# A change to a kernel

A Trainium2 kernel in raw Bass. Each change is traced through the code before it is run; then its result is given, and at the end why.

## The inputs

From the reference program:

~~~python
kernel_name = 'mk_decoder_postln_d1_seqx_r8_5a9664'
~~~

The reference program's inputs, by name, type and shape:

~~~text
x: float32 [64, 64, 128]
ctx_1024: float32 [64, 64, 128]
L0_attn_mask: bool [4, 256]
L0_attn_W_qk: float32 [128, 1024]
L0_attn_W_v: float32 [128, 128]
L0_attn_W_out: float32 [128, 128]
L0_attn_b_out: float32 [128]
L0_attn_conv: float32 [8, 21]
L0_xattn_w_igate: float32 [4, 384]
L0_xattn_b_igate: float32 [4]
L0_xattn_w_fgate: float32 [4, 384]
L0_xattn_b_fgate: float32 [4]
L0_xattn_ln_weight: float32 [128]
L0_ffn_shared_up: float32 [1, 128, 512]
L0_ffn_shared_down: float32 [1, 512, 128]
L0_ffn_routed_up: float32 [8, 128, 512]
L0_ffn_routed_down: float32 [8, 512, 128]
L0_ffn_router_w: float32 [128, 8]
~~~

## The kernel

This version passes the check below. Parts that the changes do not touch are left out, as marked.

~~~python
import concourse.bass as bass
from concourse import mybir
from contextlib import ExitStack
F32 = mybir.dt.float32
F32R = mybir.dt.float32r
BF16 = mybir.dt.bfloat16
I32 = mybir.dt.int32
ALU = mybir.AluOpType
ACT = mybir.ActivationFunctionType
AX = mybir.AxisListType
P = 128
B, S, D = 64, 64, 128
NT = B * S // P
GT = 4
NG = NT // GT
W = GT * P
H, DQ = 8, 64
DV = D // H
MAXPOS = 10
NH, DH = 4, 32
FF, E = 512, 8
FC = FF // P
FILL_TILES = 2 * NT + E
SLOT_TILES = FILL_TILES - 1
EARLY = 24
IN_LOOP = 56
LATE = SLOT_TILES - EARLY
ROW = D + 2
GATE, DEST = D, D + 1
DUMP = 9
REG = B * S + P
NR = NG // 2
RT = 2 * GT
BIG = 1e30
LN_EPS = 1e-5
N_CONST, N_TABLES = 20, 27
class Steps:
    def __init__(self, eng, sem):
        self.eng, self.sem, self.base, self.n = eng, sem, 0, 0
    def __call__(self, ins):
        self.n += 1
        ins.then_inc(self.sem, 1)
        self.eng.wait_ge(self.sem, self.base + self.n)
    def start(self, base):
        self.base, self.n = base, 0
def pause(eng, sem, value, passed):
    eng.wait_ge(sem, value)
    eng.sem_inc(passed, 1)
def spread(ap, shape):
    return ap.unsqueeze(len(shape) - 1).broadcast_to(shape)
def decoder_layer(nc, x, ctx_in, w_qk, w_v, w_out, b_out, conv, w_ig, b_ig, w_fg, b_fg, ln_w,
                  sh_up, sh_down, ro_up, ro_down, router_w, out):
    es = ExitStack()
    def sb(name, shape, dt=F32):
        return es.enter_context(nc.sbuf_tensor(name, shape, dt))
    def sem(name):
        return es.enter_context(nc.semaphore(name))
    pair = es.enter_context(nc.psum_tensor("pair", [P, 2, 512], F32))
    bank = [pair[:, n, :] for n in range(2)]
    bank += [es.enter_context(nc.psum_tensor(f"bank{n}", [P, 512], F32)) for n in range(2, 8)]
    x_tok = x.rearrange("(t a) s d -> (a s) t d", a=2)
    ctx_tok = ctx_in.rearrange("(t a) s d -> (a s) t d", a=2)
    out_tok = out.rearrange("(t a) s d -> (a s) t d", a=2)
    conv_pad = nc.dram_tensor("conv_pad", (H, P), F32, kind="Internal").ap()
    slots = nc.dram_tensor("slots", (E * REG + FILL_TILES * P, ROW), F32, kind="Internal").ap()
    routed = nc.dram_tensor("routed", (2 * B * S + DUMP * P, D), F32, kind="Internal").ap()
    tkr = sb("tkr", [P, NT, ROW])
    tok = tkr[:, :, 0:D]
    x2T = sb("x2T", [P, NT * P])
    wup = sb("wup", [P, E * FF])
    wdn = sb("wdn", [P, E * FC * D])
    sup = sb("sup", [P, FF])
    sdn = sb("sdn", [P, FC, D])
    ident = sb("ident", [P, P])
    identb = sb("identb", [P, P], BF16)
# ... lines 76 to 91 left out
    HR = P // GT
# ... lines 93 to 98 left out
    xT = sb("xT", [P, W])
    zbuf = sb("zbuf", [P, max(H * W, NT * ROW)])
    z = [a[:, 0:H * W].rearrange("p (h w) -> p h w", h=H) for a in (zbuf, wup)]
    tk1 = zbuf[:, 0:NT * ROW].rearrange("p (t r) -> p t r", r=ROW)
    prob = sb("prob", [P, GT, H * S])
    wqk = prob[:, 0:2, :].rearrange("p a b -> p (a b)")
# ... lines 105 to 151 left out
    hrs = sb("hrs", [P, GT * NH])
    mvf = sb("mvf", [P, NT, 2])
    lnf = sb("lnf", [P, NT])
    rstdf = sb("rstdf", [P, NT])
    shift = sb("shift", [P, NT])
    lg = sb("lg", [P, RT, E])
    m8 = sb("m8", [P, RT])
# ... lines 159 to 163 left out
    io_e = sb("io_e", [P, E])
    io_128 = sb("io_128", [1, NT])
    io_full = sb("io_full", [1, NT])
    io_tau = sb("io_tau", [1, LATE])
    io_reg = sb("io_reg", [1, E])
# ... lines 169 to 174 left out
    slotf = sb("slotf", [P, 2, RT])
    slot = sb("slot", [P, 2, NT], I32)
    one8 = sb("one8", [1, E])
    cnt = sb("cnt", [1, E])
    padi = sb("padi", [1, E], I32)
    gt = sb("gt", [1, E, NT])
    ntile = sb("ntile", [1, E])
    ctile = sb("ctile", [1, E])
# ... lines 183 to 189 left out
    texp = sb("texp", [1, LATE])
    texpi = sb("texpi", [1, SLOT_TILES], I32)
    toff = sb("toff", [1, LATE])
    toffi = sb("toffi", [1, SLOT_TILES], I32)
    prefill = x2T[:, 0:DUMP * ROW].rearrange("p (b r) -> p b r", r=ROW)
    shT = [qblk[a][:, :, :, :].rearrange("p n h s -> p (n h s)").rearrange("p (c w) -> p c w", w=W) for a in range(2)]
    NX = 8
# ... lines 197 to 207 left out
    res_ok stat_ok mv_ok lnv_ok rstd_ok x1_ok asteps cs_ok x1T_ps x1T_ok cT_ps cT_ok g_ps
    vc_ps nrm_ok nsq_ok fabs_ok fexp_ok flog_ok igsteps al_ok rh_ok mrow_ok emx_ok floor_ok qblk_ok
    vals_ok dd_ps decay_ok c_ok u_ps h_ok hsq_ok hva_ok hn_ok hln_ok hrs_ok res1_ok mv1_ok lnv1_ok
    rstd1_ok x2_ok bsteps x2T_ps lg_ps lg_ok lmax_ok lexp_ok tokb_ok lnd_ok fl_ps hlw_ok
    tk_ok x2e_ok shift_ok rsteps hotb_ok rank_ps rk_ok slot_ok cnt_ok toff_ok st_pad iota_ok
    pre_ok shu_ps sh_ok shd_ps shk_ps base_ok xr_ps xrT_ok up_ps wst_ok hT_ok y_ps y_ok passed_pool
    passed_dve passed_act passed_pe mv2_ok lnv2_ok rstd2_ok fina_ok find_ok tot_ps st_fin st_out""".split()
    s = {n: sem(n) for n in names}
# ... lines 216 to 219 left out
    def g4(t):
        return bass.ds(t, GT)
    SH_BANK = [0, 1, 7, 3]
    FIN_BANK = [4, 5, 0, 1, 2, 3, 6, 7]
    A_TILES = [(3, g + 1) for g in range(NG - 3)] + [(4, NG - 2), (0, NG - 2), (4, NG - 1)]
    D_TILES = [(1, g + 1) for g in range(NG - 3)] + [(0, NG - 3), (4, NG - 2), (0, NG - 2)]
    def total(t):
        g, k = t // GT, t % GT
        return bank[FIN_BANK[g]][:, k * D:(k + 1) * D]
    def x_bank(g):
        return bank[4 if g == 0 else 0]
    def c_bank(g):
        return bank[5 if g == 0 else 1]
    block = es.enter_context(nc.Block())
    @block.sync
    def _(sp):
        def load_x(g):
            r = slice(g * GT, g * GT + GT)
            if g > 1:
                sp.wait_ge(s["ld_tok"], 16 * (g - 1))
            sp.dma_start(tok[:, r, :], x_tok[:, r, :]).then_inc(s["ld_tok1" if g == 1 else "ld_tok"], 16)
        sp.dma_start(cin[:, :], conv).then_inc(s["ld_conv"], 16)
        load_x(0)
# ... lines 243 to 262 left out
        sp.dma_start(sdn[:, :, :], sh_down[0].rearrange("(c p) h -> p c h", p=P)).then_inc(s["ld_sh"], 16)
        sp.dma_start(wdn[:, :].rearrange("p (e c h) -> p e c h", e=E, c=FC),
                     ro_down.rearrange("e (c p) h -> p e c h", p=P)).then_inc(s["ld_wdn"], 16)
        def context(g):
            if g > 0:
                sp.wait_ge(s["cT_ps"], g)
            sp.dma_start(cs[:, :, :], ctx_tok[:, g * GT:g * GT + GT, :]).then_inc(s["cs_ok"], 16)
        def second_copy(g):
            r = slice(g * GT, g * GT + GT)
            sp.wait_ge(s["x2_ok"], GT * g + GT)
            if g > 0:
                sp.wait_ge(s["tk_ok"], 16 * g)
            sp.dma_start(tk1[:, r, 0:D], tok[:, r, :]).then_inc(s["tk_ok"], 16)
# ... lines 276 to 283 left out
        def load_slots(t, n):
            row = sp.value_load(toffi[0:1, bass.ds(t, 1)], min_val=0, max_val=E * REG + (SLOT_TILES - 1) * P)
            sp.dma_start(xr[n][:, :], slots[bass.ds(row, P), :]).then_inc(ld_xr[n], 16)
        def slot_loop(lo, hi):
            with sp.Fori(lo, hi) as i:
                for n in range(NX):
                    sp.wait_ge(sc_y[n % 4], 16 * (2 * i - 1 + n // 4))
                    load_slots(i * NX + n, n)
# ... lines 292 to 297 left out
        for e in range(E):
            row = sp.value_load(padi[0:1, e:e + 1], min_val=0, max_val=E * REG - P)
            sp.dma_start(slots[bass.ds(row, P), :], slots[E * REG + e * P:E * REG + e * P + P, :]).then_inc(s["st_pad"], 16)
        slot_loop(1, EARLY // NX)
        sp.wait_ge(s["toff_ok"], 2)
        sp.wait_ge(s["st_pad"], 16 * E)
        for b in range(NR // 2, NR):
            sp.wait_ge(scat[b], 16 * 2 * RT)
        slot_loop(EARLY // NX, SLOT_TILES // NX)
        for n in range(SLOT_TILES % NX):
            sp.wait_ge(sc_y[n % 4], 16 * (2 * (SLOT_TILES // NX) - 1 + n // 4))
            load_slots(SLOT_TILES - SLOT_TILES % NX + n, n)
        for n in range(4):
            sp.wait_ge(sc_y[n], 16 * len(range(n, SLOT_TILES, 4)))
        for g in range(NG):
            r = slice(g * GT, g * GT + GT)
            if g >= 2:
                sp.wait_ge(ld_y[max(g - 3, 0)], 32)
            for k, y in enumerate((y0, y1)):
                sp.dma_start(y[:, r, :], routed[k * B * S:(k + 1) * B * S, :].rearrange("(p t) d -> p t d", t=NT)[:, r, :])\
                    .then_inc(ld_y[g], 16)
        for g in range(NG):
# ... lines 320 to 325 left out
    def _(pool):
        st = Steps(pool, s["const_p"])
        def x_lo(g, q):
            pool.wait_ge(s["xhi_ok"], g + 1)
            pool.wait_ge(s["z_ps"], H * g)
            pool.wait_ge(s["xT_ok"], g + 1)
            pool.tensor_tensor(xT_lo[:, :], xTp[q][:, :], xT_hi[:, :], ALU.subtract).then_inc(s["xlo_ok"], 1)
        def bias_in(g):
            r = g4(g * GT) if not isinstance(g, int) else slice(g * GT, g * GT + GT)
            pool.wait_ge(s["ld_attn"], 16 * 3)
            pool.wait_ge(s["xT_ps"], g + 1)
            pool.tensor_tensor(tok[:, r, :], tok[:, r, :], bout[:, :].unsqueeze(1).broadcast_to([P, GT, D]), ALU.add)\
                .then_inc(s["tokb_ok"], 1)
# ... lines 339 to 349 left out
                                  pattern=[[0, NH], [1, S]], channel_multiplier=-1))
        st(pool.memset(trib[:, :], 1.0))
        st(pool.affine_select(out=trib[:, :], in_=trib[:, :], compare_op=ALU.is_gt, fill=0.0, base=0,
                              pattern=[[1, P]], channel_multiplier=-1))
        st(pool.memset(cen[:, :], -1.0 / DH))
        for h in range(NH):
            v = cen[:, h * DH:(h + 1) * DH]
            st(pool.affine_select(out=v, in_=v, compare_op=ALU.is_ge, fill=0.0, base=-h * DH, pattern=[[0, DH]], channel_multiplier=1))
            st(pool.affine_select(out=v, in_=v, compare_op=ALU.is_ge, fill=0.0, base=(h + 1) * DH - 1, pattern=[[0, DH]], channel_multiplier=-1))
        st(pool.tensor_tensor(cen[:, :], cen[:, :], ident[:, :], ALU.add))
        st(pool.iota(io_e[:, :], [[-1, E]], base=E, channel_multiplier=0, allow_small_or_imprecise_dtypes=True))
        st(pool.iota(io_128[:, :], [[P, NT]], base=0, channel_multiplier=0, allow_small_or_imprecise_dtypes=True))
        st(pool.iota(io_reg[:, :], [[REG, E]], base=0, channel_multiplier=0, allow_small_or_imprecise_dtypes=True))
        st(pool.iota(io_full[:, :], [[P, NT]], base=P - 1, channel_multiplier=0, allow_small_or_imprecise_dtypes=True))
        st(pool.iota(io_tau[:, :], [[1, LATE]], base=0, channel_multiplier=0, allow_small_or_imprecise_dtypes=True))
        st(pool.iota(ext[:, :, 0], [[REG, E]], base=0, channel_multiplier=0, allow_small_or_imprecise_dtypes=True))
        st(pool.iota(tkr[:, :, :].bitcast(I32)[:, :, DEST], [[1, NT]], base=0, channel_multiplier=NT))
        bias_in(0)
        x_lo(1, 1)
        bias_in(1)
        st(pool.memset(prefill[:, :, :], 0.0))
        pool.iota(prefill[:, :, :].bitcast(I32)[:, :, DEST], [[P, DUMP]], base=2 * B * S,
                  channel_multiplier=1).then_inc(s["pre_ok"], 1)
        for q in range(2):
            pool.memset(qblk[q][:, :, :, :], 0.0).then_inc(s["qzero_ok"], 1)
        with pool.Fori(1, NG // 2) as i:
            for n in range(2):
                bias_in(2 * i + n)
                x_lo(2 * i + n, n)
        def weighted(g):
            pool.wait_ge(s["h_ok"], 2 * g + 2)
            if g > 0:
                pool.wait_ge(s["res1_ok"], g)
            pool.tensor_tensor(hlw[:, :, :].rearrange("p (k h) d -> p k (h d)", k=GT),
                               hst[g % 2][:, :, :].rearrange("p (k h) d -> p k (h d)", k=GT),
                               lnw[:, :].unsqueeze(1).broadcast_to([P, GT, D]), ALU.mult).then_inc(s["hlw_ok"], 1)
        def scatter(n):
            t, k = n // 2, n % 2
            g = t // GT
            if n % (2 * GT) == 0:
                pool.wait_ge(s["slot_ok"], g // 2 + 1)
                pool.wait_ge(s["tk_ok"], 16 * (g + 1))
            pool.indirect_dma_start(slots, bass.IndirectOffsetOnAxis(ap=slot[:, k, t:t + 1], axis=0),
                                    (tkr, tk1)[k][:, t, :], None).then_inc(scat[g // 2], 16)
        def in_group(g):
            first = 2 * GT * (g - 5)
            pool.wait_ge(s["dd_ps"], GT * g + 1)
            scatter(first)
            pool.wait_ge(s["dd_ps"], GT * g + 2)
            scatter(first + 1)
            pool.wait_ge(s["dd_ps"], GT * g + 3)
            scatter(first + 2)
            pool.wait_ge(s["u_ps"], GT * g + 1)
            scatter(first + 3)
            pool.wait_ge(s["dd_ps"], GT * g + 4)
            scatter(first + 4)
            pool.wait_ge(s["u_ps"], GT * g + 2)
            scatter(first + 5)
            pool.wait_ge(s["lg_ps"], g - 1)
            scatter(first + 6)
            pool.wait_ge(s["u_ps"], GT * g + 4)
            scatter(first + 7)
        def in_shared(g):
            first = 2 * GT * 3 + 2 + 4 * (g - 1)
            pool.wait_ge(s["shu_ps"], FC * g + 2)
            scatter(first)
            pool.wait_ge(s["shu_ps"], FC * g + FC)
            scatter(first + 1)
            pool.wait_ge(s["shk_ps"], 3 * (g - 1) + 2)
            scatter(first + 2)
            pool.wait_ge(s["shd_ps"], g)
            scatter(first + 3)
        pool.wait_ge(s["s_ps"], NT)
        pool.iota(tk1[:, :, :].bitcast(I32)[:, :, DEST], [[1, NT]], base=B * S, channel_multiplier=NT).then_inc(s["iota_ok"], 1)
        pool.wait_ge(s["iota_ok"], 1)
        for g in range(1, NG + 1):
            weighted(g - 1)
            if 5 <= g < NG:
                in_group(g)
        pool.wait_ge(s["x2T_ps"], NG - 1)
        scatter(2 * GT * 3)
        pool.wait_ge(s["lg_ps"], NG - 1)
        scatter(2 * GT * 3 + 1)
        for g in range(1, NG):
            in_shared(g)
        pool.wait_ge(s["shk_ps"], 3 * (NG - 1) + 2)
        scatter(IN_LOOP - 2)
        pool.wait_ge(s["shd_ps"], NG)
        scatter(IN_LOOP - 1)
        def rows_out(t, n):
            pause(pool, s["y_ok"], t + 1, s["passed_pool"])
            pool.indirect_dma_start(routed, bass.IndirectOffsetOnAxis(ap=xr[n][:, :].bitcast(I32)[:, DEST:DEST + 1], axis=0),
                                    yr[n % 4][:, :], None).then_inc(sc_y[n % 4], 16)
        for t in range(2 * NX):
            rows_out(t, t % NX)
            if t % 2 == 0 and IN_LOOP + t // 2 < 2 * NT:
                scatter(IN_LOOP + t // 2)
        with pool.Fori(2, SLOT_TILES // NX) as i:
            for n in range(NX):
                rows_out(NX * i + n, n)
        for n in range(SLOT_TILES % NX):
            rows_out(SLOT_TILES - SLOT_TILES % NX + n, n)
    @block.scalar
    def _(act):
        def x_hi(g, q):
            act.wait_ge(s["xT_ok"], g + 1)
            act.wait_ge(s["z_ps"], H * g)
            act.activation(xT_hi[:, :], xTp[q][:, :], ACT.Copy).then_inc(s["xhi_ok"], 1)
        def x_evac(g, q):
            act.wait_ge(s["xT_ps"], g + 1)
            act.activation(xTp[q][:, :], bank[7][:, :], ACT.Copy).then_inc(s["xT_ok"], 1)
        def z_evac(g, h, q):
            act.wait_ge(s["z_ps"], H * g + h + 1)
            act.activation(z[q][:, h, :], bank[4 + h % 2][:, :], ACT.Copy).then_inc(s["z_ok"], 1)
        def exps(g, k):
            act.wait_ge(s["logit_ok"], GT * g + k + 1)
            act.activation(prob[:, k, :], prob[:, k, :], ACT.Exp).then_inc(s["exp_ok"], 1)
        def pT_evac(g, k):
            act.wait_ge(s["pT_ps"], GT * g + k + 1)
            act.activation(probT[:, :], bank[6][:, :], ACT.Copy).then_inc(s["pT_ok"], 1)
        def oT_evac(g, k):
            act.wait_ge(s["oT_ps"], GT * g + k + 1)
            act.activation(oT[:, :], bank[2 + k % 2][:, 136:136 + P], ACT.Copy).then_inc(s["oT_ok"], 1)
        def rsqrt(mv_sem, need, src, ln_out, ln_sem, r_out, r_sem, count):
            act.wait_ge(mv_sem, need)
            act.activation(ln_out, src, ACT.Ln, bias=eps[:, 0:1]).then_inc(ln_sem, 1)
            act.wait_ge(ln_sem, count)
            act.activation(r_out, ln_out, ACT.Exp, scale=-0.5).then_inc(r_sem, 1)
        def v_evac(g, first):
            act.wait_ge(s["v_ps"], g + 1)
            if not first:
                act.wait_ge(s["av_ps"], GT * g)
            for half in range(2):
                r = slice(half * S, half * S + S)
                act.activation(vblk[r, :, half, 0:DV], bank[7][r, :].rearrange("p (n d) -> p n d", d=DV),
                               ACT.Copy).then_inc(s["v_ok"], 1)
        def turned_x(g):
            act.wait_ge(s["x1T_ps"], g + 1)
            act.activation(xTp[g % 2][:, :], x_bank(g)[:, :], ACT.Copy).then_inc(s["x1T_ok"], 1)
        def turned_ctx(g):
            act.wait_ge(s["cT_ps"], g + 1)
            act.activation(cT[g % 2][:, :], c_bank(g)[:, :], ACT.Copy).then_inc(s["cT_ok"], 1)
        def queries(g, h):
            r = slice(h * DH, (h + 1) * DH)
            act.activation(qblk[g % 2][r, :, h, :], x_bank(g)[r, :].rearrange("p (n s) -> p n s", s=S),
                           ACT.Copy).then_inc(s["qblk_ok"], 1)
        def values(g):
            act.wait_ge(s["vc_ps"], g + 1)
            act.activation(vals[g % 2][:, :, :, 0:DH], c_bank(g)[:, :].rearrange("p (k h d) -> p k h d", k=GT, h=NH),
                           ACT.Copy).then_inc(s["vals_ok"], 1)
        def gates(g):
            act.wait_ge(s["g_ps"], g + 1)
            act.activation(flog[:, :], bank[7][:, 0:P], ACT.Abs, bias=bf[:, 0:1]).then_inc(s["fabs_ok"], 1)
            act.activation(fpre[:, :], bank[7][:, 0:P], ACT.Identity, bias=bf[:, 0:1])
            act.wait_ge(s["fabs_ok"], g + 1)
            act.activation(flog[:, :], flog[:, :], ACT.Exp, scale=-1.0).then_inc(s["fexp_ok"], 1)
            act.wait_ge(s["fexp_ok"], g + 1)
            act.activation(flog[:, :], flog[:, :], ACT.Ln, bias=1.0).then_inc(s["flog_ok"], 1)
        def maxima(g):
            act.wait_ge(s["mrow_ok"], g + 1)
            act.activation(emx[:, :], mrow[:, :], ACT.Exp, scale=-1.0).then_inc(s["emx_ok"], 1)
            for h in range(NH):
                act.activation(rh[g % 2][:, :, h, :], amax[:, :].rearrange("p (a s) -> p a s", a=2), ACT.Identity,
                               scale=row[:, NH + h:NH + h + 1], bias=row[:, h:h + 1]).then_inc(s["rh_ok"], 1)
# ... lines 514 to 558 left out
        def rsqrt_a(g):
            rsqrt(s["mv_ok"], GT * g + GT, mv[:, :, 1], lnv[:, :], s["lnv_ok"], rstd[:, :], s["rstd_ok"], g + 1)
# ... lines 561 to 567 left out
        for w in range(2):
            for e in range(2):
                act.activation(wq_cut[0][:, w, :, e, :], wqk_cut[:, w, :, e, :], ACT.Copy,
                               scale=DQ ** -0.5 if w == 0 else 1.0).then_inc(s["wq_ok"], 1)
        act.wait_ge(s["xlo_ok"], 1)
        x_evac(0, 0)
# ... lines 574 to 579 left out
        group_a(0, 0, True, first=True)
        with act.Fori(0, (NG - 4) // 2) as i:
            for n in range(2):
                group_a(2 * i + 1 + n, 1 - n, True)
# ... lines 584 to 592 left out
        def x2_keep(g):
            act.wait_ge(s["x2T_ps"], g + 1)
            act.activation(x2T[:, g * W:(g + 1) * W], bank[2][:, :], ACT.Copy).then_inc(s["x2e_ok"], 1)
        def probabilities(r):
            act.wait_ge(s["lmax_ok"], r + 1)
            act.activation(lg[:, :, :], lg[:, :, :], ACT.Exp).then_inc(s["lexp_ok"], 1)
        def floors(g):
            act.wait_ge(s["fl_ps"], g + 1)
            act.activation(floor[g % 2][:, :, :], bank[7][:, 2 * P:3 * P].rearrange("p (k r) -> p k r", k=GT)[:, :, 0:NH],
                           ACT.Copy).then_inc(s["floor_ok"], 1)
        def decays(g, k):
            act.wait_ge(s["dd_ps"], GT * g + k + 1)
            act.activation(decay[:, k % 2, :], bank[3 + k % 2][:, 256:512], ACT.Exp).then_inc(s["decay_ok"], 1)
        def heads_of(j):
            return bank[5 + j][:, 0:264].rearrange("p (n d) -> p n d", d=DH + 1)[:, :, 0:DH]
        def heads_keep(g):
            act.wait_ge(s["nrm_ok"], g + 1)
            if g >= 2:
                act.wait_ge(s["hlw_ok"], g - 1)
            for j in range(2):
                act.activation(hst[g % 2][:, 8 * j:8 * j + 8, :], heads_of(j), ACT.Copy).then_inc(s["h_ok"], 1)
        def squares(g):
            for j in range(2):
                act.activation(hsq[:, 8 * j:8 * j + 8, :], heads_of(j), ACT.Square).then_inc(s["hsq_ok"], 1)
            act.activation(nsq[:, :], nrm[:, :, :].rearrange("p k h -> p (k h)"), ACT.Square, scale=LN_EPS ** 0.5,
                           bias=neps[:, 0:1]).then_inc(s["nsq_ok"], 1)
        def rsqrt_h(g):
            act.wait_ge(s["hva_ok"], g + 1)
            act.activation(hln[:, :], hva[:, :], ACT.Ln).then_inc(s["hln_ok"], 1)
            act.wait_ge(s["hln_ok"], g + 1)
            act.activation(hrs[:, :], hln[:, :], ACT.Exp, scale=-0.5).then_inc(s["hrs_ok"], 1)
        def rsqrt_x(g):
            rsqrt(s["mv1_ok"], GT * g + GT, mv[:, :, 1], lnv[:, :], s["lnv1_ok"], rstd[:, :], s["rstd1_ok"], g + 1)
        def group_b(g):
# ... lines 627 to 660 left out
            if g == NG - 1:
                rsqrt_x(g - 1)
            if g >= 3 and g % 2 == 1:
                probabilities((g - 3) // 2)
            if second:
                turned_x(g + 2)
        def x2_high(g):
            if g >= 2:
                act.wait_ge(s["shu_ps"], FC * (g - 1))
            act.wait_ge(s["x2e_ok"], g + 1)
            act.activation(x2_hi[g % 2], x2T[:, g * W:(g + 1) * W], ACT.Copy).then_inc(s["xhi_ok"], 1)
# ... lines 672 to 685 left out
        def shared_gelu(g):
            for c in range(FC):
                act.wait_ge(s["shu_ps"], FC * g + c + 1)
                act.activation(shT[g % 2][:, c, :], bank[SH_BANK[c]][:, :], ACT.Gelu).then_inc(s["sh_ok"], 1)
        x2_keep(NG - 2)
# ... lines 691 to 703 left out
        def gelu(t, n):
            act.wait_ge(s["up_ps"], t + 1)
            act.activation(hT[:, n % 2, :], bank[2 + n % 2][:, :], ACT.Gelu).then_inc(s["hT_ok"], 1)
        with act.Fori(0, SLOT_TILES // 2) as i:
            for n in range(2):
                gelu(2 * i + n, n)
        if SLOT_TILES % 2:
            gelu(SLOT_TILES - 1, 0)
        act.preload_act_table_set("natural_log_exp_and_others")
        def last_rstd(g):
            r = slice(g * GT, g * GT + GT)
            act.wait_ge(s["mv2_ok"], GT * g + GT)
            act.activation(lnf[:, r], mvf[:, r, 1], ACT.Ln, bias=eps[:, 0:1]).then_inc(s["lnv2_ok"], 1)
            act.wait_ge(s["lnv2_ok"], g + 1)
            act.activation(rstdf[:, r], lnf[:, r], ACT.Exp, scale=-0.5).then_inc(s["rstd2_ok"], 1)
        def last_act(g):
            act.wait_ge(s["shift_ok"], min(g + 1, NG - 1))
            for t in range(g * GT, g * GT + A_TILES[g][0]):
                m = act.activation(fin[:, t, :], total(t), ACT.Identity, scale=rstdf[:, t:t + 1], bias=shift[:, t:t + 1])
            m.then_inc(s["fina_ok"], 1)
# ... lines 724 to 730 left out
    def _(pe):
        mm = pe.matmul
        def warm(n):
            for _ in range(n):
                mm(bank[4][:, 0:P], ident[:, :], ident[:, :], start=True, stop=True)
        def x_turn(g):
            if g == 0:
                pe.wait_ge(s["ld_tok"], 16)
            if g == 1:
                pe.wait_ge(s["ld_tok1"], 16)
                pe.wait_ge(s["xT_ok"], 1)
            if g >= 2:
                pe.wait_ge(s["ld_tok"], 16 * g)
                pe.wait_ge(s["v_ok"], 2 * (g - 1))
            for k in range(GT):
                m = pe.transpose(bank[7][:, k * P:(k + 1) * P], tok[:, g * GT + k, :], ident[:, :])
            m.then_inc(s["xT_ps"], 1)
        def z_mm(g, h):
            if h == 0:
                pe.wait_ge(s["xlo_ok"], g + 1)
            if g > 0 or h >= 2:
                pe.wait_ge(s["z_ok"], H * g + h - 1)
            mm(bank[4 + h % 2][:, :], wq_hi[:, h, :], xT_hi[:, :], start=True, stop=False)
            mm(bank[4 + h % 2][:, :], wq_lo[:, h, :], xT_hi[:, :], start=False, stop=False)
            mm(bank[4 + h % 2][:, :], wq_hi[:, h, :], xT_lo[:, :], start=False, stop=True).then_inc(s["z_ps"], 1)
        def proj(g, k):
            pe.wait_ge(s["oT_ok"], GT * g + k + 1)
            mm(bank[2 + k % 2][:, 264:264 + D], oT[:, :], wo[:, :], start=True, stop=True).then_inc(s["pr_ps"], 1)
        def out_turn(g, k):
            pe.wait_ge(s["o_ok"], GT * g + k + 1)
            pe.transpose(bank[2 + k % 2][:, 136:136 + P], o[:, :], ident[:, :]).then_inc(s["oT_ps"], 1)
# ... lines 762 to 774 left out
        def values(g):
            pe.wait_ge(s["xT_ok"], min(g + 2, NG))
            for k in range(GT):
                for a in range(2):
                    for half in range(2):
                        m = mm(bank[7][half * S:(half + 1) * S, k * P + a * 64:k * P + a * 64 + 64],
                               xTp[g % 2][:, k * P + a * S:k * P + a * S + S],
                               wv[:, :].rearrange("p (j e d) -> p e j d", e=2, d=DV)[:, half],
                               start=True, stop=True)
            m.then_inc(s["v_ps"], 1)
        def prob_turn(g, k):
            pe.wait_ge(s["exp_ok"], GT * g + k + 1)
            pe.wait_ge(s["pT_ok"], GT * g + k + 1)
            for j in range(4):
                m = pe.transpose(bank[6][:, j * P:(j + 1) * P], prob[:, k, j * P:(j + 1) * P], ident[:, :])
            m.then_inc(s["pT_ps"], 1)
        def heads(g, k):
            pe.wait_ge(s["pT_ok"], GT * g + k + 2)
            pe.wait_ge(s["res_ok"], GT * g + k + 3)
            if k == 0:
                pe.wait_ge(s["v_ok"], 2 * g + 2)
            for j in range(4):
                for a in range(2):
                    m = mm(bank[2 + k % 2][a * S:(a + 1) * S, j * 34:j * 34 + 34],
                           probT[:, j * P + a * S:j * P + a * S + S],
                           vblk[:, k * 8 + a * 4 + j, :, :], start=True, stop=True)
            m.then_inc(s["av_ps"], 1)
# ... lines 802 to 853 left out
        def turn_ctx(g):
            if g > 0:
                pe.wait_ge(s["vals_ok"], g)
            pe.wait_ge(s["cs_ok"], 16 * (g + 1))
            for k in range(GT):
                m = pe.transpose(c_bank(g)[:, k * P:(k + 1) * P], cs[:, k, :], ident[:, :])
            m.then_inc(s["cT_ps"], 1)
        def turn_x(g):
            if g > 0:
                pe.wait_ge(s["qblk_ok"], NH * g)
            pe.wait_ge(s["x1_ok"], GT * g + GT)
            for k in range(GT):
                m = pe.transpose(x_bank(g)[:, k * P:(k + 1) * P], tok[:, g * GT + k, :], ident[:, :])
            m.then_inc(s["x1T_ps"], 1)
        def centred(g):
            for k in range(GT):
                m = mm(c_bank(g)[:, k * P:(k + 1) * P], cT[g % 2][:, k * P:(k + 1) * P], cen[:, :], start=True, stop=True)
            m.then_inc(s["vc_ps"], 1)
        def gates(g):
            pe.wait_ge(s["x1T_ok"], g + 1)
            pe.wait_ge(s["cT_ok"], g + 1)
            if g > 0:
                pe.wait_ge(s["floor_ok"], g)
            for ty in range(2):
                for n, src in enumerate((xTp[g % 2], cT[g % 2])):
                    for k in range(GT):
                        m = mm(bank[7][k * HR:(k + 1) * HR, ty * P:(ty + 1) * P], wg[n][:, ty, :], src[:, k * P:(k + 1) * P],
                               start=(n == 0), stop=(n == 1), skip_group_check=True)
            m.then_inc(s["g_ps"], 1)
# ... lines 883 to 908 left out
        out_turn(NG - 1, 2)
        pe.wait_ge(s["read_ok"], NT)
        turn_ctx(1)
        heads(NG - 1, 3)
# ... lines 913 to 916 left out
        def floors(g):
            pause(pe, s["emx_ok"], g + 1, s["passed_pe"])
            pe.transpose(bank[7][:, 2 * P:3 * P], emx[:, :], ident[:, :]).then_inc(s["fl_ps"], 1)
# ... lines 920 to 937 left out
        def av(g, k):
            q = g % 2
            if k == 0:
                pe.wait_ge(s["vals_ok"], g + 1)
            if g > 0 and k % 2 == 0:
                pe.wait_ge(s["hsq_ok"], 2 * g - 1 + k // 2)
            pause(pe, s["c_ok"], GT * g + k + 1, s["passed_pe"])
            for h in range(NH):
                for a in range(2):
                    r = slice(a * S, (a + 1) * S)
                    c = (k % 2) * 132 + h * 33
                    m = mm(bank[5 + k // 2][r, c:c + 33], cmat[r, k % 2, h * S:(h + 1) * S],
                           vals[q][r, k, h, :], start=True, stop=True)
            m.then_inc(s["u_ps"], 1)
        def x2_turn(g):
            pe.wait_ge(s["x2_ok"], GT * g + GT)
            if g > 0:
                pe.wait_ge(s["lg_ok"], g)
            if g >= 2:
                pe.wait_ge(s["rk_ok"], min(g // 2, NR - 2) if g < NG - 2 else (g + 1) // 2 - 1)
            for k in range(GT):
                m = pe.transpose(bank[2][:, k * P:(k + 1) * P], tok[:, g * GT + k, :], ident[:, :])
            m.then_inc(s["x2T_ps"], 1)
        def router(g):
            pe.wait_ge(s["x2e_ok"], g + 1)
            for k in range(GT):
                m = mm(bank[2][:, k * E:(k + 1) * E], x2T[:, g * W + k * P:g * W + (k + 1) * P], rw[:, :], start=True, stop=True)
            m.then_inc(s["lg_ps"], 1)
        def ranks(r):
            pe.wait_ge(s["hotb_ok"], r + 1)
            pe.wait_ge(s["lg_ok"], 2 * r + 2 if r != NR - 2 else NG - 1)
            hb = hotb[:, :, :].rearrange("p t e -> p (t e)")
            mm(bank[2][:, 0:RT * E], trib[:, :], hb, start=True, stop=True)
            mm(bank[2][:, RT * E:2 * RT * E], onesb[:, :], hb, start=True, stop=True).then_inc(s["rank_ps"], 1)
        def sh_up_mm(g, chunks=range(FC)):
            for c in chunks:
                if g >= 1:
                    pe.wait_ge(s["sh_ok"], FC * (g - 1) + c + 1)
                if c == 0:
                    pe.wait_ge(s["xlo_ok"], NG + 2 + g)
                u, f = bank[SH_BANK[c]][:, :], slice(c * P, (c + 1) * P)
                mm(u, sup_hi[:, f], x2_hi[g % 2], start=True, stop=False)
                mm(u, sup_lo[:, f], x2_hi[g % 2], start=False, stop=False)
                mm(u, sup_hi[:, f], x2_lo[g % 2], start=False, stop=True).then_inc(s["shu_ps"], 1)
        def group_b(g):
            now, last = 0 <= g < NG, 0 <= g - 2 < NG
# ... lines 984 to 988 left out
            if after:
                gates(g + 1)
            if g >= 4 and g % 2 == 0:
                ranks((g - 4) // 2)
            if after:
# ... lines 994 to 1017 left out
            if g == NG - 1:
                pe.wait_ge(s["c_ok"], NT - 1)
                sh_up_mm(0, [3])
            if last:
# ... lines 1022 to 1024 left out
            if now:
                av(g, 3)
        pe.wait_ge(s["res_ok"], NT + GT)
        for g in range(NG):
            group_b(g)
        def sh_down_mm(g):
            pe.wait_ge(s["sh_ok"], FC * g + FC)
            if g >= 2:
                pe.wait_ge(s["base_ok"], g - 1)
            for k in range(GT):
                for c in range(FC):
                    m = mm(bank[4 + g % 2][:, k * D:(k + 1) * D], shT[g % 2][:, c, k * P:(k + 1) * P], sdn[:, c, :],
                           start=(c == 0), stop=(c == FC - 1))
                m.then_inc(s["shk_ps"] if k < GT - 1 else s["shd_ps"], 1)
        def hot_pe(n):
            for _ in range(n):
                mm(bank[4][:, 0:P], ident[:, :], ident[:, :], start=True, stop=True)
        pe.wait_ge(s["c_ok"], NT)
        hot_pe(8)
        x2_turn(NG - 2)
# ... lines 1045 to 1060 left out
        def expert(t):
            return pe.value_load(texpi[0:1, bass.ds(t, 1)], min_val=0, max_val=E - 1)
        def turn(t, n, i):
            pe.wait_ge(ld_xr[n % NX], 16 * (i + 1))
            if not (isinstance(t, int) and t < 2):
                pe.wait_ge(s["xrT_ok"], t - 1)
            pe.transpose(bank[n % 2][:, 0:P], xr[n % NX][:, 0:D], ident[:, :]).then_inc(s["xr_ps"], 1)
        def up(t, n):
            pe.wait_ge(s["wst_ok"], t + 1)
            pe.wait_ge(s["xrT_ok"], t + 1)
            if not (isinstance(t, int) and t < 2):
                pe.wait_ge(s["hT_ok"], t - 1)
            for c in range(FC):
                m = mm(bank[2 + n % 2][:, c * P:(c + 1) * P], wst[:, n % 2, c * P:(c + 1) * P], xrT[:, n % 2, :],
                       start=True, stop=True)
            m.then_inc(s["up_ps"], 1)
        def down(t, n):
            e = expert(t)
            pe.wait_ge(s["hT_ok"], t + 1)
            if not (isinstance(t, int) and t < 2):
                pe.wait_ge(s["y_ok"], t - 1)
            for c in range(FC):
                m = mm(bank[6 + n % 2][:, 0:D], hT[:, n % 2, c * P:(c + 1) * P],
                       wdn[:, bass.ds(e * (FC * D) + c * D, D)], start=(c == 0), stop=(c == FC - 1))
            m.then_inc(s["y_ps"], 1)
        def step(t, n, i, lo=True, hi=True):
            if hi:
                turn(t, n, i)
            if (not isinstance(t, int)) or (t >= 1 and t - 1 < SLOT_TILES):
                up(t - 1, n - 1)
            if (not isinstance(t, int)) or (t >= 2 and t - 2 < SLOT_TILES):
                down(t - 2, n - 2)
        def base_in(g):
            if g == 0:
                pe.wait_ge(s["base_ok"], NG)
            if g == 2:
                pe.wait_ge(s["xrT_ok"], SLOT_TILES)
            if g == 4:
                pe.wait_ge(s["hT_ok"], SLOT_TILES)
            if g == 6:
                pe.wait_ge(s["y_ok"], SLOT_TILES)
            mm(bank[FIN_BANK[g]][:, :], ident[:, :], tok[:, g * GT:g * GT + GT, :], start=True, stop=False, skip_group_check=True)
        def sums(g):
            r = slice(g * GT, g * GT + GT)
            pe.wait_ge(ld_y[g], 32)
            mm(bank[FIN_BANK[g]][:, :], ident[:, :], y0[:, r, :], start=False, stop=False, skip_group_check=True)
            mm(bank[FIN_BANK[g]][:, :], ident[:, :], y1[:, r, :], start=False, stop=True, skip_group_check=True).then_inc(s["tot_ps"], 1)
        pe.wait_ge(s["sh_ok"], FC * NG)
        sh_down_mm(NG - 1)
        pe.wait_ge(s["toff_ok"], 1)
# ... lines 1111 to 1114 left out
        for t in range(NX):
            step(t, t, 0, hi=t >= 2)
        with pe.Fori(1, EARLY // NX) as i:
            for n in range(NX):
                step(i * NX + n, n, i)
        pe.wait_ge(s["toff_ok"], 2)
        with pe.Fori(EARLY // NX, SLOT_TILES // NX) as i:
            for n in range(NX):
                step(i * NX + n, n, i)
        for t in range(SLOT_TILES - SLOT_TILES % NX, SLOT_TILES + 2):
            step(t, t, t // NX, hi=t < SLOT_TILES)
        for g in range(NG):
            base_in(g)
# ... lines 1128 to 1130 left out
    def _(dve):
# ... lines 1132 to 1149 left out
        for w in range(2):
            for e in range(2):
                dve.wait_ge(s["wq_ok"], 2 * w + e + 1)
                stt(wq_cut[1][:, w, :, e, :], wqk_cut[:, w, :, e, :], DQ ** -0.5 if w == 0 else 1.0, wq_cut[0][:, w, :, e, :],
                    ALU.mult, ALU.subtract).then_inc(s["wqlo_ok"], 1)
        for q in range(2):
# ... lines 1156 to 1182 left out
        def layernorm(g, mv_sem, rstd_sem, src, dst, done):
            dve.wait_ge(rstd_sem, g + 1)
            for k in range(GT):
                tsc(dst[:, k, :], src[:, k, :], mv[:, k, 0:1], rstd[:, k:k + 1],
                    ALU.subtract, ALU.mult).then_inc(done, 1)
        def scores(g, k, st):
            dve.wait_ge(s["s_ps"], GT * g + k + 1)
            p3 = prob[:, k, :].rearrange("p (h j) -> p h j", h=H)
            tt(prob[:, k, :].rearrange("p (e x) -> p e x", e=2), pair[:, :, 0:256],
               bias[:, :, :].rearrange("p (e c) j -> p e (c j)", e=2), ALU.add).then_inc(s["read_ok"], 1)
            dve.wait_ge(s["read_ok"], GT * g + k + 1)
            st(dve.tensor_reduce(negmax[:, k, :], p3, AX.X, ALU.max))
            tt(p3, p3, spread(negmax[:, k, :], [P, H, S]), ALU.subtract).then_inc(s["logit_ok"], 1)
        def head_out(g, k, st):
            dve.wait_ge(s["av_ps"], GT * g + k + 1)
            u = bank[2 + k % 2][:, 0:136].rearrange("p (h d) -> p h d", h=H)
            st(dve.reciprocal(rden[:, k, :], u[:, :, DV]))
            tt(o[:, :].rearrange("p (h d) -> p h d", h=H), u[:, :, 0:DV],
               spread(rden[:, k, :], [P, H, DV]), ALU.mult).then_inc(s["o_ok"], 1)
        def residual(g, k):
            dve.wait_ge(s["pr_ps"], GT * g + k + 1)
            if k == 0:
                dve.wait_ge(s["tokb_ok"], g + 1)
            tt(res[:, k, :], bank[2 + k % 2][:, 264:264 + D], tok[:, g * GT + k, :], ALU.add).then_inc(s["res_ok"], 1)
            dve.wait_ge(s["res_ok"], GT * g + k + 1 + GT)
            dve.bn_stats(stats[:, k, :], res[:, k, :]).then_inc(s["stat_ok"], 1)
            pause(dve, s["stat_ok"], GT * g + k + 1, s["passed_dve"])
            dve.bn_aggr(mv[:, k, :], stats[:, k, :]).then_inc(s["mv_ok"], 1)
        ast = Steps(dve, s["asteps"])
        A_STEPS = 2 * GT
        def x1_out(g):
            layernorm(g, s["mv_ok"], s["rstd_ok"], res, tok[:, g4(g * GT), :], s["x1_ok"])
            dve.wait_ge(s["x1_ok"], GT * g + GT)
        ist = Steps(dve, s["igsteps"])
        I_STEPS = 4
# ... lines 1218 to 1231 left out
        def group_a(g, first=False, last=False):
            ast.start(0 if first else g * A_STEPS - 1)
            scores(g, 0, ast)
            if not first:
# ... lines 1236 to 1250 left out
            residual(g, 1)
            assert ast.n == A_STEPS - (1 if first else 0)
        group_a(0, first=True)
        with dve.Fori(1, NG - 1) as g:
            group_a(g)
        group_a(NG - 1, last=True)
# ... lines 1257 to 1263 left out
        def score(g, k):
            t = GT * g + k
            dve.wait_ge(s["decay_ok"], t + 1)
            if t >= 2:
                dve.wait_ge(s["u_ps"], t - 1)
            stt(cmat[:, k % 2, :], bank[3 + k % 2][:, 0:256], DH ** -0.5, decay[:, k % 2, :],
                ALU.mult, ALU.mult).then_inc(s["c_ok"], 1)
        def normaliser(g):
            dve.wait_ge(s["u_ps"], GT * g + GT)
            dve.wait_ge(s["floor_ok"], g + 1)
            for j in range(2):
                u = bank[5 + j][:, 0:264].rearrange("p (n d) -> p n d", d=DH + 1)
                m = dve.tensor_reduce(nrm[:, 2 * j:2 * j + 2, :].rearrange("p k h -> p (k h)"), u[:, :, DH:DH + 1], AX.X, ALU.max,
                                      apply_absolute_value=True)
                if j == 1:
                    bst(m)
            stt(nrm[:, :, :], floor[g % 2][:, :, :], 1e11, nrm[:, :, :], ALU.min, ALU.max).then_inc(s["nrm_ok"], 1)
        def logits_out(g):
            if g >= 2 and g % 2 == 0:
                dve.wait_ge(s["hotb_ok"], g // 2)
            pause(dve, s["lg_ps"], g + 1, s["passed_dve"])
            dve.tensor_copy(lg[:, (g % 2) * GT:(g % 2) * GT + GT, :], bank[2][:, 0:GT * E].rearrange("p (k e) -> p k e", k=GT)).then_inc(s["lg_ok"], 1)
        def variance(g):
            dve.wait_ge(s["hsq_ok"], 2 * g + 2)
            bst(dve.tensor_reduce(hva[:, :], hsq[:, :, :], AX.X, ALU.add))
            dve.wait_ge(s["nsq_ok"], g + 1)
            stt(hva[:, :], hva[:, :], 1.0 / DH, nsq[:, :], ALU.mult, ALU.add).then_inc(s["hva_ok"], 1)
        def residual_b(g):
            dve.wait_ge(s["hrs_ok"], g + 1)
            dve.wait_ge(s["hlw_ok"], g + 1)
            tt(hlw[:, :, :], hlw[:, :, :], spread(hrs[:, :], [P, GT * NH, DH]), ALU.mult).then_inc(s["hn_ok"], 1)
            dve.wait_ge(s["hn_ok"], g + 1)
            h3 = hlw[:, :, :].rearrange("p (k h) d -> p k (h d)", k=GT)
            tt(res[:, :, :], h3, tok[:, g4(g * GT), :], ALU.add).then_inc(s["res1_ok"], 1)
            dve.wait_ge(s["res1_ok"], g + 1)
        def moments_b(g):
            for k in range(GT):
                m = dve.bn_stats(stats[:, k, :], res[:, k, :])
            m.then_inc(s["lnd_ok"], 1)
            pause(dve, s["lnd_ok"], g + 1, s["passed_dve"])
            for k in range(GT):
                dve.bn_aggr(mv[:, k, :], stats[:, k, :]).then_inc(s["mv1_ok"], 1)
        def x2_out(g):
            layernorm(g, s["mv1_ok"], s["rstd1_ok"], res, tok[:, g * GT:g * GT + GT, :], s["x2_ok"])
# ... lines 1308 to 1310 left out
        def route_logits(b):
            dve.wait_ge(s["lg_ok"], 2 * b + 2)
            r(dve.tensor_reduce(m8[:, :], lg[:, :, :], AX.X, ALU.max))
            tt(lg[:, :, :], lg[:, :, :], spread(m8[:, :], full), ALU.subtract).then_inc(s["lmax_ok"], 1)
# ... lines 1315 to 1333 left out
        def rank_out(b):
            dve.wait_ge(s["rank_ps"], b + 1)
            dve.tensor_copy(rk[:, :, :, :].rearrange("p k t e -> p (k t e)"), bank[2][:, 0:2 * RT * E]).then_inc(s["rk_ok"], 1)
        def route_slots(b):
            dve.wait_ge(s["rk_ok"], b + 1)
            fl = lambda a: a[:, :, :].rearrange("p e t -> p (e t)")
            r(dve.tensor_copy(ext[:, :, 1:RT + 1], rk[:, 1, :, :].rearrange("p t e -> p e t")))
            r(dve.tensor_tensor_scan(fl(cume), fl(segm), fl(ext), 0.0, ALU.mult, ALU.add))
            r(dve.tensor_copy(ext[:, :, 0], cume[:, :, RT]))
            r(tt(sl[:, :, :], rk[:, 0, :, :], cume[:, :, 0:RT].rearrange("p e t -> p t e"), ALU.add))
            r(tt(sel[:, :, :, :], sl[:, :, :].unsqueeze(1).broadcast_to([P, 2, RT, E]), hot[:, :, :, :], ALU.mult))
            r(dve.tensor_reduce(slotf[:, :, :], sel[:, :, :, :], AX.X, ALU.add))
            dve.tensor_copy(slot[:, :, b * RT:b * RT + RT], slotf[:, :, :]).then_inc(s["slot_ok"], 1)
        def tiles_of(rows, edge):
            r(tt(cnt[:, :], rows, io_reg[:, :], ALU.subtract))
            r(tt(gt[:, :, :], spread(cnt[:, :], [1, E, NT]), edge[:, :].unsqueeze(1).broadcast_to([1, E, NT]), ALU.is_gt))
            r(dve.tensor_reduce(ntile[:, :], gt[:, :, :], AX.X, ALU.add))
        def table(lo, n, tau):
            tiles, to = [1, n, E], slice(lo, lo + n)
            r(tt(tcmp[:, 0:n, :], ctile[:, :].unsqueeze(1).broadcast_to(tiles), spread(io_tau[:, 0:n], tiles), ALU.is_le))
            r(dve.tensor_reduce(texp[:, 0:n], tcmp[:, 0:n, :], AX.X, ALU.add))
            r(tsc(texp[:, 0:n], texp[:, 0:n], float(E - 1), None, ALU.min))
            r(dve.tensor_copy(texpi[:, to], texp[:, 0:n]))
            r(tt(tcmp[:, 0:n, :], tcmp[:, 0:n, :], skip[:, :].unsqueeze(1).broadcast_to(tiles), ALU.mult))
            r(dve.tensor_reduce(toff[:, 0:n], tcmp[:, 0:n, :], AX.X, ALU.add))
            r(stt(toff[:, 0:n], tau[:, 0:n], float(P), toff[:, 0:n], ALU.mult, ALU.add))
            dve.tensor_copy(toffi[:, to], toff[:, 0:n]).then_inc(s["toff_ok"], 1)
        def half_counts():
            dve.wait_ge(s["slot_ok"], NR // 2)
            r(dve.tensor_copy(half[:, :], cume[0:1, :, RT]))
        def early_table():
            tiles_of(half[:, :], io_full)
            r(dve.tensor_tensor_scan(ctile[:, :], one8[:, :], ntile[:, :], 0.0, ALU.mult, ALU.add))
            r(tsc(skip[:, :], ntile[:, :], -float(P), float(REG), ALU.mult, ALU.add))
            r(dve.memset(capf[:, 0:1], 0.0))
            r(tsc(capf[:, 1:E + 1], ctile[:, :], float(EARLY), None, ALU.min))
            r(dve.memset(used[:, E:E + 1], 0.0))
            r(tt(used[:, 0:E], capf[:, 1:E + 1], capf[:, 0:E], ALU.subtract))
            r(tt(more[:, :], used[:, 1:E + 1], used[:, 0:E], ALU.subtract))
            r(tsc(tau0[:, :], io_tau[:, :], used[:, 0:1], None, ALU.add))
            table(0, EARLY, io_tau)
        def late_table():
            dve.wait_ge(s["slot_ok"], NR)
            last = cume[0:1, :, RT]
            dve.tensor_copy(padi[:, :], last).then_inc(s["cnt_ok"], 1)
            tiles_of(last, io_128)
            r(tt(ntile[:, :], ntile[:, :], used[:, 0:E], ALU.subtract))
            r(dve.tensor_tensor_scan(ctile[:, :], one8[:, :], ntile[:, :], 0.0, ALU.mult, ALU.add))
            r(tt(ntile[:, :], more[:, :], ntile[:, :], ALU.subtract))
            r(tsc(skip[:, :], ntile[:, :], float(P), float(REG), ALU.mult, ALU.add))
            dve.wait_ge(s["toff_ok"], 1)
            table(EARLY, LATE, tau0)
        def base(g):
            dve.wait_ge(s["shd_ps"], g + 1)
            dve.wait_ge(scat[g // 2], 16 * 2 * RT)
            dve.wait_ge(s["tk_ok"], 16 * (g + 1))
            tg = tok[:, g * GT:g * GT + GT, :]
            stt(tg, tg, 2.0, bank[4 + g % 2][:, :].rearrange("p (k d) -> p k d", k=GT),
                ALU.mult, ALU.add).then_inc(s["base_ok"], 1)
        def group_b(g):
            now, before, last, after = 0 <= g < NG, 0 <= g - 1 < NG, 0 <= g - 2 < NG, 0 <= g + 1 < NG
            placed, chosen = g >= 4 and g % 2 == 0, g >= 3 and g % 2 == 1
            if now:
                score(g, 0)
# ... lines 1398 to 1430 left out
        def x2_low(g):
            dve.wait_ge(s["xhi_ok"], NG + 2 + g)
            if g >= 2:
                dve.wait_ge(s["shu_ps"], FC * (g - 1))
            tt(x2_lo[g % 2], x2T[:, g * W:(g + 1) * W], x2_hi[g % 2], ALU.subtract).then_inc(s["xlo_ok"], 1)
        dve.wait_ge(s["const_p"], N_TABLES)
# ... lines 1437 to 1470 left out
        def x_out(t, n):
            dve.wait_ge(s["xr_ps"], t + 1)
            dve.tensor_copy(xrT[:, n % 2, :], bank[n % 2][:, 0:P]).then_inc(s["xrT_ok"], 1)
        def w_out(t, n):
            e = dve.value_load(texpi[0:1, bass.ds(t, 1)], min_val=0, max_val=E - 1)
            if not (isinstance(t, int) and t < 2):
                pause(dve, s["up_ps"], t - 1, s["passed_dve"])
            dve.tensor_copy(wst[:, n % 2, :], wup[:, bass.ds(e * FF, FF)]).then_inc(s["wst_ok"], 1)
        def y_out(t, n, times):
            dve.wait_ge(s["y_ps"], t + 1)
            if not (isinstance(t, int) and t < 4):
                dve.wait_ge(sc_y[n % 4], 16 * times)
            tsc(yr[n % 4][:, :], bank[6 + n % 2][:, 0:D], xr[n % NX][:, GATE:GATE + 1], None,
                ALU.mult).then_inc(s["y_ok"], 1)
        def step(t, n, i):
            known = isinstance(t, int)
            if not known or 2 <= t < SLOT_TILES:
                w_out(t, n)
                x_out(t, n)
            if not known or (t >= 2 and t - 2 < SLOT_TILES):
                y_out(t - 2, n - 2, (t - 2) // 4 if known else 2 * i + (n - 2) // 4)
# ... lines 1492 to 1509 left out
        def statistics(g):
            dve.wait_ge(s["tot_ps"], g + 1)
            if g >= 1:
                dve.wait_ge(s["mv2_ok"], GT * g)
            for k in range(GT):
                m = dve.bn_stats(stats[:, k, :], total(g * GT + k))
            m.then_inc(s["stat_ok"], 1)
            pause(dve, s["stat_ok"], NT + g + 1, s["passed_dve"])
            for k in range(GT):
                dve.bn_aggr(mvf[:, g * GT + k, :], stats[:, k, :]).then_inc(s["mv2_ok"], 1)
        def shifts(g):
            r = slice(g * GT, g * GT + GT)
            dve.wait_ge(s["rstd2_ok"], g + 1)
            stt(shift[:, r], mvf[:, r, 0], -1.0, rstdf[:, r], ALU.mult, ALU.mult).then_inc(s["shift_ok"], 1)
        def fourth(g, lo, hi):
            if g != NG - 2:
                dve.wait_ge(s["fina_ok"], A_TILES[g][1])
            for t in range(g * GT + lo, g * GT + hi):
                m = tsc(fin[:, t, :], total(t), mvf[:, t, 0:1], rstdf[:, t:t + 1], ALU.subtract, ALU.mult)
            if hi == GT:
                m.then_inc(s["find_ok"], 1)
# ... lines 1531 to 1542 left out
_INS = ['x', 'ctx_1024', 'L0_attn_W_qk', 'L0_attn_W_v', 'L0_attn_W_out', 'L0_attn_b_out', 'L0_attn_conv',
        'L0_xattn_w_igate', 'L0_xattn_b_igate', 'L0_xattn_w_fgate', 'L0_xattn_b_fgate', 'L0_xattn_ln_weight',
        'L0_ffn_shared_up', 'L0_ffn_shared_down', 'L0_ffn_routed_up', 'L0_ffn_routed_down', 'L0_ffn_router_w']
def kernel(**inputs):
# ... lines 1547 to 1552 left out
    for name in _INS:
        a = _np.ascontiguousarray(inputs[name])
        arrays[f"in_{name}"] = a
        args.append(nc.dram_tensor(f"in_{name}", a.shape, _mybir.dt.from_np(a.dtype), kind="ExternalInput").ap())
    out = nc.dram_tensor("out_x", (64, 64, 128), _mybir.dt.float32, kind="ExternalOutput").ap()
# ... lines 1558 to 1561 left out
~~~

## The check

Each version is built for the chip and then run in the instruction-level simulator with its race detector on. The run must end, and the outputs must be finite and agree with the reference within bounds. A version can fail by a data race, a semaphore race, a deadlock, NaN or inf, wrong values, a read of memory that it has not written, or a refusal by the build. The simulator fills memory that was never written with NaN and refuses most reads of bytes that still belong to an earlier tile.

## Change 1, to the kernel above

~~~diff
--- before.py
+++ after.py
@@ -23,7 +23,7 @@
 FILL_TILES = 2 * NT + E
 SLOT_TILES = FILL_TILES - 1
 EARLY = 24
-IN_LOOP = 56
+AHEAD, IN_LOOP = 25, 57
 LATE = SLOT_TILES - EARLY
 ROW = D + 2
 GATE, DEST = D, D + 1
@@ -392,25 +392,29 @@
             pool.indirect_dma_start(slots, bass.IndirectOffsetOnAxis(ap=slot[:, k, t:t + 1], axis=0),
                                     (tkr, tk1)[k][:, t, :], None).then_inc(scat[g // 2], 16)
         def in_group(g):
-            first = 2 * GT * (g - 5)
+            first = 7 * (g - 5)
             pool.wait_ge(s["dd_ps"], GT * g + 1)
             scatter(first)
             pool.wait_ge(s["dd_ps"], GT * g + 2)
             scatter(first + 1)
+            if g < NG - 1:
+                pool.wait_ge(s["vc_ps"], g + 2)
+            else:
+                pool.wait_ge(s["shu_ps"], 2)
+            scatter(first + 2)
             pool.wait_ge(s["dd_ps"], GT * g + 3)
-            scatter(first + 2)
-            pool.wait_ge(s["u_ps"], GT * g + 1)
             scatter(first + 3)
             pool.wait_ge(s["dd_ps"], GT * g + 4)
             scatter(first + 4)
-            pool.wait_ge(s["u_ps"], GT * g + 2)
+            pool.wait_ge(s["u_ps"], GT * g + 3)
             scatter(first + 5)
-            pool.wait_ge(s["lg_ps"], g - 1)
+            if g == NG - 1:
+                pool.wait_ge(s["shu_ps"], FC)
+                scatter(first + 7)
+            pool.wait_ge(s["u_ps"], GT * g + 4)
             scatter(first + 6)
-            pool.wait_ge(s["u_ps"], GT * g + 4)
-            scatter(first + 7)
         def in_shared(g):
-            first = 2 * GT * 3 + 2 + 4 * (g - 1)
+            first = AHEAD + 4 * (g - 1) + (1 if g > 2 else 0)
             pool.wait_ge(s["shu_ps"], FC * g + 2)
             scatter(first)
             pool.wait_ge(s["shu_ps"], FC * g + FC)
@@ -427,12 +431,19 @@
             if 5 <= g < NG:
                 in_group(g)
         pool.wait_ge(s["x2T_ps"], NG - 1)
-        scatter(2 * GT * 3)
+        scatter(AHEAD - 3)
         pool.wait_ge(s["lg_ps"], NG - 1)
-        scatter(2 * GT * 3 + 1)
+        scatter(AHEAD - 2)
+        pool.wait_ge(s["shu_ps"], FC + 1)
+        scatter(AHEAD - 1)
         for g in range(1, NG):
             in_shared(g)
-        pool.wait_ge(s["shk_ps"], 3 * (NG - 1) + 2)
+            if g == 2:
+                pool.wait_ge(s["lg_ps"], NG)
+                scatter(AHEAD + 8)
+        pool.wait_ge(s["shk_ps"], 3 * (NG - 1) + 1)
+        scatter(IN_LOOP - 3)
+        pool.wait_ge(s["shk_ps"], 3 * (NG - 1) + 3)
         scatter(IN_LOOP - 2)
         pool.wait_ge(s["shd_ps"], NG)
         scatter(IN_LOOP - 1)
@@ -440,11 +451,11 @@
             pause(pool, s["y_ok"], t + 1, s["passed_pool"])
             pool.indirect_dma_start(routed, bass.IndirectOffsetOnAxis(ap=xr[n][:, :].bitcast(I32)[:, DEST:DEST + 1], axis=0),
                                     yr[n % 4][:, :], None).then_inc(sc_y[n % 4], 16)
-        for t in range(2 * NX):
+        for t in range(EARLY):
             rows_out(t, t % NX)
-            if t % 2 == 0 and IN_LOOP + t // 2 < 2 * NT:
-                scatter(IN_LOOP + t // 2)
-        with pool.Fori(2, SLOT_TILES // NX) as i:
+            if t % 3 == 0 and IN_LOOP + t // 3 < 2 * NT:
+                scatter(IN_LOOP + t // 3)
+        with pool.Fori(EARLY // NX, SLOT_TILES // NX) as i:
             for n in range(NX):
                 rows_out(NX * i + n, n)
         for n in range(SLOT_TILES % NX):
~~~

### Trace

1. Hunks in order.
 - Constants: `AHEAD, IN_LOOP = 25, 57` replaces 56. This changes scatter numbering only; no buffer changes size.
 - `in_group`: 7 scatters per group (8 in the last), with new waits on `vc_ps`, `shu_ps` and `u_ps`. The waits on `lg_ps` and on the first two `u_ps` counts of a group go.
 - `in_shared`: new `first`.
 - Between and after: `AHEAD` scatters, a wait on `lg_ps` NG, and waits on `shk_ps` 22 and 24.
 - `rows_out`: 24 static trips, a scatter every third, and a Fori from 3.

2. Constants: NT=32, GT=4, NG=8, NR=4, RT=8, NX=8, SLOT_TILES=71, EARLY=24. Scatters 0 to 63 must each occur once, because `scat[b]` is awaited at 16·16=256 and batch b holds n=16b to 16b+15.
 - `in_group`: g=5 gives 0–6, g=6 gives 7–13, g=7 gives 14–19, then 21, then 20.
 - Then 22, 23, 24.
 - `in_shared(1)` gives 25–28 and `in_shared(2)` gives 29–32; `AHEAD + 8` is 33.
 - g=3 has first 25+8+1=34, so 34–37; g=4 gives 38–41, g=5 42–45, g=6 46–49, g=7 50–53.
 - Then 54, 55, 56. In the loop, t=0,3,…,18 gives 57–63; t=21 gives 64, which the guard `< 2 * NT` drops.

 Every number occurs exactly once, so each `scat` reaches 256.

3. Does the swap of 20 and 21 skip a guard? The guard fires at `n % (2 * GT) == 0`, that is at 0, 8, 16, 24, 32, 40, 48, 56. 16 is issued third in g=7, before 17–21. 8 is issued second in g=6, after 7, which group 0's guard covers. 24 is `AHEAD - 1`, 32 is the last of `in_shared(2)` and precedes 33, 40 and 48 sit third in g=4 and g=6, and 56 is `IN_LOOP - 1`. Every scatter follows its group's `slot_ok` and `tk_ok` waits on the Pool stream.

4. Do the removed `lg_ps` and `u_ps` waits leave a scatter unordered? A scatter reads `slot`, `tkr`/`tk1` and writes `slots`. `slot` comes under `slot_ok`. The token bytes come under `tk_ok`, since `second_copy` itself waits `x2_ok`. Neither rests on `lg_ps` or `u_ps`, and `weighted` has its own `h_ok` and `res1_ok` waits. The removed waits were pacing.

5. New wait in g=5,6: `vc_ps` ≥ 7 and 8. `centred` increments once per group, total 8, so the value is reachable. Can Pool stall something that `centred(g+1)` needs? While it waits, Pool withholds `weighted(g)`, whose first consumer is `residual_b(g)`. The printed lag in `group_b`, `last = 0 <= g - 2 < NG`, puts the finishing work of a group behind it. `centred(g+1)` needs the turned context, which does not come from `hlw`. The exact place in `group_b` is left out; the printed dependences form no cycle.

6. g=7: `shu_ps` ≥ 2, then dd 31, dd 32, `u_ps` 31, `shu_ps` ≥ 4, `u_ps` 32. Shared group 0 gives four increments; its last chunk is printed: `pe.wait_ge(s["c_ok"], NT - 1)` then `sh_up_mm(0, [3])`, ahead of `av(g, 3)`. Chunks 0–2 are in left-out lines; they must precede for chunk order, and they use x2 of group 0, not `weighted(7)`. Count 4 is met before `u_ps` 32 in PE program order. No cycle shows.

7. `shu_ps` ≥ 5 before 24: chunk 0 of `sh_up_mm(1)`. `in_shared(1)` next asks 6, so this is monotone and reachable.

8. Base cycle. `base(g)` waits `scat[g // 2]` = 256, and `sh_down_mm(g)` for g≥2 waits `base_ok` g-1.
 - `base(2)` now needs scatter 31, third in `in_shared(2)`, at `shk_ps` ≥ 5: two increments into `sh_down_mm(1)`. `base(2)` itself waits `shd_ps` 3, later than that. No cycle.
 - `base(4)` needs scatter 47 at `shu_ps` ≥ 28, that is `sh_up_mm(6)`, which precedes `sh_down_mm(6)` by `sh_ok`.

9. The wait `lg_ps` ≥ 8 before 33 is the delicate one: scatter 33 belongs to batch 2, so `base(4)` and hence `sh_down_mm(6)` depend on `router(7)`. `x2_turn(7)` needs `rk_ok` ≥ 3, so `rank_out(2)` on DVE. Scatter 32 already needs `slot_ok` 3, so `rank_out(2)` has to stand before `base(4)` on DVE in the old code as well. On PE, `sh_down_mm(NG - 1)` stands alone after `sh_ok` 32, so all `sh_up_mm` lie earlier, and `sh_up_mm(7)` needs `x2T` from `x2_turn(7)`. The position of `router(7)` against `sh_down_mm(6)` is in left-out lines 1045–1060; nothing printed puts it after. A residual risk remains.

10. Tail: `shk_ps` ≥ 22 and ≥ 24. Each `sh_down_mm` gives three, so the total is 24: reachable, both from `sh_down_mm(7)`. That call needs `base_ok` 6, so `base(5)`, so batch 2 (up to 47), issued earlier. `shd_ps` 8 follows. These close.

11. Routed loop. The last scatter, 63, now follows `rows_out(18)`, needing `y_ok` 19; before it followed `rows_out(14)`. Does tile 18 depend on batch 3? SP loads tiles 8 to 23 in `slot_loop(1, EARLY // NX)` and only afterwards waits `scat[b]` for b=2,3. PE runs steps to 23 before `toff_ok` 2, and `down(18)` is step 20. On DVE `y_out(18)` is step 20.
 `base(6)` and `base(7)` need batch 3. Their place is left out; in the old code they had to follow `y_out(14)`, step 16, so they cannot stand after the first eight steps. If the DVE loop has the printed PE bounds 1 to 3, the next boundary is after step 23, with `y_ok` at 22, above 19.

12. Row loop counts: static 0–23, Fori(3, 8) gives 24–63, remainder 64–70, total 71. Buffer `t % NX` equals n, and 24 is a multiple of 8 and of 4, so `sc_y[n % 4]` keeps its sequence.

13. Do late scatters race with early loads of `slots`? Now 60–63 can overlap loads of tiles up to 23. Early tiles come from `tiles_of(half[:, :], io_full)`: only tiles whose 128 rows lie within the half count, all from batches 0 and 1. Batches 2 and 3 continue after `cume`, in other rows. SP waits all batches before late loads. The Trainium skill's DMA page says that only the completion semaphore orders a dependent DMA; the full 256 is awaited here.

14. Are source bytes overwritten while scatters run longer? `base` overwrites `tok` only after `scat`. The y loads come after all `sc_y`, so after late loads and all scatters. Nothing new is written on Pool, and the operands are the old ones.

15. Forecast: counts cover 0–63 exactly, guards precede their users, and added waits are reachable. The riskiest new dependence is scatter 33 on `lg_ps` 8 feeding `base(4)`, supported by `x2_turn(7)` having to precede `sh_up_mm(7)`. The riskiest access is the scatter of 63 beside early loads, closed by the `io_full` half-count table. A pass is expected, with deadlock as the leftover possibility.

Verdict before the run: it passes the check (chance of passing: 83 in 100).

### Result

The version passed the check. It also gave the right result on a Trainium2 chip.

## Why change 1 passed

A near version deadlocked:

~~~text
DeadlockException: Deadlock detected!
simulate(): machine quiescent with 33 timeline(s) still parked — deadlock:
  core 0 I-1214: parked on SemWait { wait: SyncWait { sync_type: semaphore, id: 207, ant_name: Some("shu_ps"), wait_mode: sem_ge_imm, wait_value: Some(22), wait_reg: None }, receive_overhead_ns: 8 }
  core 0 I-132: parked on SemWait { wait: SyncWait { sync_type: semaphore, id: 203, ant_name: Some("toff_ok"), wait_mode: sem_ge_imm, wait_value: Some(1), wait_reg: None }, receive_overhead_ns: 0 }
[cut]
~~~

From that version to this one:

~~~diff
--- before.py
+++ after.py
@@ -409,4 +409,7 @@
             pool.wait_ge(s["u_ps"], GT * g + 3)
             scatter(first + 5)
+            if g == NG - 1:
+                pool.wait_ge(s["shu_ps"], FC)
+                scatter(first + 7)
             pool.wait_ge(s["u_ps"], GT * g + 4)
             scatter(first + 6)
~~~

The fragile point is the numbering. `base(g)` waits `scat[g // 2]` at 16·16 = 256, so all 16 scatters of a batch must be issued. At g=7 `first` is 14. The ordinary lines issue 14 to 20, and the code after the loop resumes at `AHEAD - 3` = 22, so only `scatter(first + 7)` supplies 21.

The near version lacks that line. `scat[1]` (scatters 16 to 31) therefore stops at 240. `base(2)` never passes, `base_ok` stays at 2, and `sh_down_mm(4)`, which waits for `base_ok` 3, cannot run.

The message fits. The wait for `shu_ps` 22 is the first wait of Pool's `in_shared(5)`, reached after `shd_ps` 4, the last shared product that `base(2)` does not block. The link back to `shu_ps` is likely DVE parked in `base(2)` before a later `x2_low`, or PE parked in `sh_down_mm(4)`; their order is in left-out lines. The `toff_ok` wait follows because DVE never reaches `early_table`; which engine I-132 is on is not printed.

The added wait is safe: `sh_up_mm(0, [3])` precedes `av(g, 3)` on PE, so `shu_ps` 4 does not depend on anything Pool withholds.

The deciding rule, a count that must equal the awaited total, comes from the code. The chip run also gave the right result.

The trace in hindsight. The forecast was right. Step 2 decided it: it listed every scatter, including 21 out of order in g=7, and found 0 to 63 each issued once, which is exactly what the near version breaks. Step 8 held the other half, `base(2)` needing batch 1. Steps 5, 6, 9 and 11 rested partly on left-out lines (the place of `centred`, chunks 0 to 2, `router(7)` and the late `base` calls). The pass settles those deadlock doubts for this version, the one on `lg_ps` 8 before scatter 33 included.

To carry over. When a change renumbers work that is spread over several code regions, list every index issued and compare the count per semaphore with the total its waiter demands. One index missing here stopped a consumer several groups later.
